# A change to a kernel

A Trainium2 kernel in raw Bass. Each change is traced through the code before it is run; then its result is given, and at the end why.

## The inputs

From the reference program:

~~~python
kernel_name = 'mk_xattn_ffn_d2_seqx_r8_77e9d5'
~~~

The reference program's inputs, by name, type and shape:

~~~text
x: float32 [4, 256, 256]
itok_BxS_13_99985: int32 [4, 256]
ctx_2048: float32 [4, 256, 256]
L0_ffn_weight: bfloat16 [256, 256]
L1_xattn_Wq: float32 [256, 256]
L1_xattn_bq: float32 [256]
L1_xattn_Wkv: float32 [256, 512]
L1_xattn_bkv: float32 [512]
L1_xattn_Wp: float32 [256, 256]
L1_xattn_bp: float32 [256]
L1_ffn_weight: float32 [256, 256]
L1_ffn_bias: float32 [256]
~~~

## The kernel

This version passes the check below. Parts that the changes do not touch are left out, as marked.

~~~python
from contextlib import ExitStack
import concourse.bass as bass
from concourse import mybir
P = 128
F32 = mybir.dt.float32
BF16 = mybir.dt.bfloat16
I16 = mybir.dt.int16
I32 = mybir.dt.int32
F16 = mybir.dt.float16
ALU = mybir.AluOpType
ACT = mybir.ActivationFunctionType
AX = mybir.AxisListType
EPS = 1e-5
ROUND = 1.5 * 2.0 ** 23
E4M3_MAX = 448.0
E4M3_MIN_NORMAL = 2.0 ** -6
# ... lines 17 to 26 stand in the diff
HALF_UNIT = 2.0 ** 24
DIVIDE_AT = 8
def build(nc, x, tok, ctx_in, w8, wq, bq, wkv, bkv, wp, bp, wt, bt, scratch, out):
    T = x.shape[0] * x.shape[1]
    D = x.shape[2]
    NT = T // P
    NK = ctx_in.shape[0] * ctx_in.shape[1]
    KT = NK // P
    E = ctx_in.shape[0]
    C = D // P
    H = 16
    HD = D // H
    NP = H // 2
# ... lines 40 to 48 stand in the diff
        def sb(name, shape, dt=F32):
            return st.enter_context(nc.sbuf_tensor(name, shape, dt))
        def sem(name):
            return st.enter_context(nc.semaphore(name))
        xs = sb("xs", [P, NT, D])
        hs = sb("hs", [P, NT, D])
        tokens = sb("tokens", [P, NT], I32)
        tri = sb("tri", [P, P])
        colsum = sb("colsum", [E * NT, P])
# ... lines 58 to 63 stand in the diff
        expert = sb("expert", [P, 2, NT])
        is_main = sb("is_main", [P, NT])
        not_main = sb("not_main", [P, NT])
        extra = sb("extra", [P, E - 1, NT])
        clamped = sb("clamped", [P, E - 1])
        tile_expert = sb("tile_expert", [P, NT], I32)
# ... lines 70 to 72 left out
        token_of = sb("token_of", [P, NT], I32)
# ... lines 74 to 76 left out
        ctxT = sb("ctxT", [P, C, NK])
        wkv_s = sb("wkv_s", [P, C, 2 * D])
# ... lines 79 to 82 left out
        bkv_b = sb("bkv_b", [P, 2 * D])
# ... lines 84 to 86 left out
        identf = sb("identf", [P, P])
# ... lines 88 to 92 left out
        kv = sb("kv", [P, KT, 2 * D])
        kmax = sb("kmax", [P, KT, H])
        kscale = sb("kscale", [P, KT, H])
        kinv = sb("kinv", [P, KT, H])
        kq = sb("kq", [P, KT, H, HD])
        krest = sb("krest", [P, KT, H, HD])
        ksplit = sb("ksplit", [P, KT * H, 4, HD], BF16)
        keysT = sb("keysT", [P, NP, NK], BF16)
        vmax = sb("vmax", [P, D])
        vmaxT = sb("vmaxT", [P, C])
        vscT = sb("vscT", [P, C])
        vinvT = sb("vinvT", [P, C])
        vdiag = sb("vdiag", [P, C, P])
# ... lines 106 to 121 left out
        stats = sb("stats", [P, NT, 6])
        mv = sb("mv", [P, NT, 2])
        vareps = sb("vareps", [P, NT])
# ... lines 125 to 132 stand in the diff
        hmax1 = sb("hmax1", [P, 1])
        h1 = sb("h1", [1, 2])
# ... lines 135 to 138 left out
        NG = NT // G
        fe = sb("fe", [P, 2, G * D])
# ... lines 141 to 148 stand in the diff
        qinv = sb("qinv", [P, NT, H])
        qint = ksplit[:, :, :, :].rearrange("p (t h) s d -> p t h (s d)", h=H)
        qT = kv[:, :, :].bitcast(BF16).rearrange("p t (j q) -> p t j q", q=P)
# ... lines 152 to 156 left out
        probT = ksplit[:, :, :, :].rearrange("p a s d -> p (a s d)").bitcast(I16).rearrange(
# ... lines 158 to 160 left out
        att = krest[:, :, :, :].rearrange("p t h d -> p t (h d)")
        attT = sb("attT", [P, 2, 2 * C, P])
# ... lines 163 to 191 stand in the diff
        keys_turned = [sem(f"keys_turned{r}") for r in range(KT)]
        vmax_ready, vdiag_ready, vn_ready, vals_ready = sem("vmax_ready"), sem("vdiag_ready"), sem("vn_ready"), sem("vals_ready")
        scaled_wp = sem("scaled_wp")
        hmax_ready, hinv_ready, hdiv_ready = sem("hmax_ready"), sem("hinv_ready"), sem("hdiv_ready")
        h8_ready, h8T_full, h8T_ready = sem("h8_ready"), sem("h8T_full"), sem("h8T_ready")
        o8_full, o8_ready, x2_ready = sem("o8_full"), sem("o8_ready"), sem("x2_ready")
        h3T_full, h3T_ready, q_full, qraw_ready = sem("h3T_full"), sem("h3T_ready"), sem("q_full"), sem("qraw_ready")
        qinv_ready, qint_ready, qcopy_ready = sem("qinv_ready"), sem("qint_ready"), sem("qcopy_ready")
        qT_full, qT_by_act, qT_by_dve = sem("qT_full"), sem("qT_by_act"), sem("qT_by_dve")
        s_full, max_ready, scaled_max, bias_ready = sem("s_full"), sem("max_ready"), sem("scaled_max"), sem("bias_ready")
        exp_done, pv_done = sem("exp_done"), sem("pv_done")
        turned = [sem(f"turned{i}") for i in range(PAIRS)]
        qcur_ready, linv_ready, att_ready, x3b_ready = sem("qcur_ready"), sem("linv_ready"), sem("att_ready"), sem("x3b_ready")
        attT_full, attT_ready, proj_full = sem("attT_full"), sem("attT_ready"), sem("proj_full")
        h4T_full, h4T_ready, tern_full, x4_ready = sem("h4T_full"), sem("h4T_ready"), sem("tern_full"), sem("x4_ready")
        def pair_turned(eng, t, w):
            eng.wait_ge(turned[w % PAIRS], t * (16 * (NP // PAIRS)) + 16 * (w // PAIRS + 1))
        def prob_of(w):
            return (prob_low if w % PAIRS < 2 else prob_high)[:, w % 2, :]
        def before(t, u, d=1):
# ... lines 212 to 223 left out
                body(t, t % NS)
        job_list = [("main", t) for t in range(FIRST_MAINS)] + [("extra", e) for e in range(1, E)]
# ... lines 226 to 232 stand in the diff
        PRODUCT_BANKS = [0, 1, 6, 7]
        block = st.enter_context(nc.Block())
        @block.sync
        def _(sp):
            for g in range(2):
                sp.dma_start(ctx[:, 4 * g:4 * g + 4, :], ctx_v[:, 4 * g:4 * g + 4, :]).then_inc(ld_ctx[g], 16)
            sp.dma_start(wkv_s[:, :, :], wkv.rearrange("(c p) n -> p c n", p=P)).then_inc(ld_wkv, 16)
            sp.dma_start(w8_s[:, :, :], w8.rearrange("(c p) n -> p c n", p=P)).then_inc(ld_w8, 16)
            sp.dma_start(wt_s[:, :, :], wt.rearrange("(c p) n -> p c n", p=P)).then_inc(ld_wt, 16)
            sp.dma_start(wq_s[:, :, :], wq.rearrange("(c p) n -> p c n", p=P)).then_inc(ld_wq, 16)
# ... lines 243 to 252 stand in the diff
                sp.dma_start_transpose(keysT[:, :, r * P:(r + 1) * P],
                                       ksplit[:, r * H:(r + 1) * H, :, :].rearrange("p a s d -> p (a s d)")).then_inc(
                                           keys_turned[r], 16)
            def attention(t, k):
                for w in range(NP):
                    sp.wait_ge(exp_done, count(t, 2 * w + 1))
                    if not (first_tile(t) and w < PAIRS):
                        sp.wait_ge(pv_done, count(*before(t, 2 * w + 1, 2 * PAIRS)))
                    sp.dma_start_transpose(probT[:, w % PAIRS, :, :], prob_of(w)).then_inc(turned[w % PAIRS], 16)
            sp.wait_ge(qT_full, NT)
            tiles(sp, attention)
        @block.gpsimd
        def _(pool):
            n = [0]
            def step(ins):
                n[0] += 1
                ins.then_inc(pool_done, 1)
                pool.wait_ge(pool_done, n[0])
            g = nc.gpsimd
            g.memset(identf[:, :], 0.0).then_inc(consts, 1)
# ... lines 273 to 277 left out
            for m in (identf, identb):
                g.affine_select(out=m[:, :], in_=m[:, :], compare_op=ALU.not_equal, fill=1.0, base=0,
# ... lines 280 to 295 stand in the diff
                if signal is None:
# ... lines 297 to 305 stand in the diff
                g.tensor_copy(extra_h[:, e, :], hs[:, b, :]).then_inc(extra_ready, 1)
                g.tensor_copy(extra_mask[:, e:e + 1], extra[:, e, b].unsqueeze(1)).then_inc(extra_ready, 1)
            g.memset(ksplit[:, :, PARTS, :], 0.0).then_inc(consts, 1)
            k3 = krest[:, :, :, :].rearrange("p r h d -> p (r h) d")
            pool.wait_ge(kround, 2)
            g.tensor_tensor(krest[:, :, :, :], kq[:, :, :, :],
                            kscale[:, :, :].unsqueeze(3).broadcast_to([P, KT, H, HD]), ALU.mult).then_inc(kd_ready, 1)
            pool.wait_ge(khi, 2)
# ... lines 314 to 324 stand in the diff
            for k in range(2):
                pool.wait_ge(sums3_ready, k + 1)
                inverse_root(k * NT // 2, (k + 1) * NT // 2, rstd3)
            def exp_bias(t, u):
# ... lines 329 to 332 left out
                g.tensor_scalar(ebias[:, slot], nmax[:, slot], qcur[:, u:u + 1], LN255,
                                ALU.mult, ALU.add).then_inc(bias_ready, 1)
            def attention(t, k):
# ... lines 336 to 339 left out
                for u in range(H):
                    exp_bias(t, u)
                    if u == H // 2:
                        g.tensor_tensor(xs[:, t, :], xs[:, t, :], bp_b[:, :], ALU.add).then_inc(x3b_ready, 1)
# ... lines 344 to 346 left out
            def fourth_root(g2):
                pool.wait_ge(sums4_ready, g2 + 1)
                inverse_root(G * g2, G * g2 + G, rstd4)
            def scatter_output(g2):
                pool.wait_ge(x4_ready, g2 + 1)
                for t in range(G * g2, G * g2 + G):
# ... lines 353 to 359 stand in the diff
            fourth_root(3)
            for g2 in range(1, NG):
                scatter_output(g2)
            pool.wait_ge(stored, 16 * NT)
        @block.scalar
# ... lines 365 to 387 stand in the diff
                             scale=rstd[:, t:t + 1]).then_inc(h2_ready, 1)
            def key_parts(s):
                k3 = krest[:, :, :, :].rearrange("p r h d -> p (r h) d")
                for i, (need, done) in enumerate(((kd_ready, khi), (krest1, kmid))):
                    if s - KEY_PARTS[i] in (0, 1):
                        rows = slice((s - KEY_PARTS[i]) * KT * H // 2, (s - KEY_PARTS[i] + 1) * KT * H // 2)
                        act.wait_ge(need, 1)
# ... lines 395 to 409 stand in the diff
            a.activation(warm[:, 1:2], half[:, 0:1], ACT.Exp).then_inc(act_done, 1)
            act.wait_ge(hinv_ready, 1)
            for g in range(NG):
                hg = hs[:, G * g:G * g + G, :].rearrange("p t d -> p (t d)")
                a.activation(hg, hg, ACT.Copy, scale=hinv[:, 0:1]).then_inc(hdiv_ready, 1)
# ... lines 415 to 420 left out
            def scale_o8(g):
# ... lines 422 to 424 left out
                a.activation(o8[:, g % 2, :], ps[:, g % 2, :], ACT.Copy, scale=sab[:, 0:1]).then_inc(o8_ready, 1)
# ... lines 426 to 430 left out
            def copy_group(g, full, dst, bank, free_after, signal):
                act.wait_ge(full, g + 1)
# ... lines 433 to 447 left out
            def head_exp(t, k, u):
# ... lines 449 to 452 left out
                a.activation(prob_of(w)[:, (u % 2) * NK:(u % 2 + 1) * NK], score_banks(k, u), ACT.Exp,
                             bias=ebias[:, u % 4:u % 4 + 1], scale=qscale[:, t, u:u + 1],
# ... lines 455 to 472 left out
        def _(dve):
            v = nc.vector
            n = [0]
            def step(ins):
                n[0] += 1
                ins.then_inc(dve_done, 1)
                dve.wait_ge(dve_done, n[0])
            dve.wait_ge(ld_tok, 16)
# ... lines 481 to 484 left out
            for e in range(1, E - 1):
                v.tensor_tensor(mask[:, e, :], ge[:, e - 1, :], ge[:, e, :], ALU.subtract)
            v.tensor_copy(mask[:, E - 1, :], ge[:, E - 2, :]).then_inc(mask_ready, 1)
            dve.wait_ge(colsum_full, 1)
            v.tensor_copy(colsum[:, :], ps[0:E * NT, 4, 0:P]).then_inc(colsum_ready, 1)
            dve.wait_ge(ranks_full, 1)
# ... lines 491 to 503 stand in the diff
            step(v.tensor_tensor(not_main[:, :], expert[:, 0, :], expert[:, 1, :], ALU.not_equal))
            step(v.tensor_copy(start_tile[:, :], clamped[:, :]))
            for e in range(1, E):
                v.scalar_tensor_tensor(extra[:, e - 1, :], expert[:, 0, :], float(e), not_main[:, :],
# ... lines 508 to 516 stand in the diff
                dve.wait_ge(wide_full, wide_uses[0])
            def wide_free(ins):
                ins.then_inc(wide_used, 1)
                dve.wait_ge(wide_used, wide_uses[0])
            def fp8_round(t, e, q, signal):
                step(v.tensor_scalar(e.bitcast(I32), t.bitcast(I32), 0x7F800000, None, ALU.bitwise_and))
                step(v.tensor_scalar(e, e, E4M3_MIN_NORMAL, E4M3_ROUND, ALU.max, ALU.mult))
                step(v.tensor_tensor(t, t, e, ALU.add))
                v.tensor_tensor(q, t, e, ALU.subtract).then_inc(signal, 1)
            def weights(r):
                if r == 0:
                    dve.wait_ge(ld_w8, 16)
                    v.tensor_reduce(wamax[:, :], w8_s[:, :, :], AX.XY, ALU.max,
                                    apply_absolute_value=True).then_inc(w_ready, 1)
                if r == 1:
                    wide_wait()
                    wide_free(v.tensor_reduce(w1[:, 0:1], ps[0:1, 5, 0:P], AX.X, ALU.max))
                    v.tensor_scalar(w1[:, 1:2], w1[:, 0:1], 1.0 / E4M3_MAX, 1e-12, ALU.mult, ALU.max).then_inc(w_ready, 1)
                if r == 3:
                    wide_wait()
                    wide_free(v.tensor_copy(w8scale[:, :], ps[:, 5, 0:1]))
                    step(v.reciprocal(w8inv[:, :], w8scale[:, :]))
                    step(v.tensor_scalar(w8t[:, :], w8_s[:, :, :].rearrange("p c n -> p (c n)"), w8inv[:, 0:1], None, ALU.mult))
                    fp8_round(w8t[:, :], w8e[:, :], w8q[:, :, :].rearrange("p c n -> p (c n)"), w_ready)
# ... lines 541 to 582 stand in the diff
                    wide_wait()
                    wide_free(v.tensor_reduce(vmaxT[:, :], ps[:, 7, 0:D].rearrange("p (c q) -> p c q", c=C),
                                              AX.X, ALU.max))
                    step(v.tensor_scalar(vscT[:, :], vmaxT[:, :], 1.0 / 127.0, 1e-8, ALU.mult, ALU.max))
                    step(v.reciprocal(vinvT[:, :], vscT[:, :]))
# ... lines 588 to 594 stand in the diff
                    step(v.tensor_scalar(thr[:, :], thr[:, :], 1.0 / D, 0.7, ALU.mult, ALU.mult))
                    for c in range(C):
                        last = v.tensor_scalar(wlow[:, c, :], wt_s[:, c, :], nthr[:, c:c + 1], None, ALU.is_lt)
                    step(last)
                    for c in range(C):
# ... lines 600 to 614 stand in the diff
                dve.wait_ge(h2_ready, t + 1)
# ... lines 616 to 627 stand in the diff
                kind, which = job_list[j]
                if kind == "extra":
                    dve.wait_ge(extra_ready, 2 * which)
                    row, rows_mask = xs[:, first_tiles[which - 1], :], extra_mask[:, which - 1:which]
                else:
                    row, rows_mask = xs[:, which, :], is_main[:, which:which + 1]
                v.scalar_tensor_tensor(row, y, rows_mask, row, ALU.mult, ALU.add).then_inc(y_added, 1)
                dve.wait_ge(y_added, j + 1)
            def second_sums(t):
                step(v.bn_stats(stats[:, t, :], xs[:, t, :]))
                v.bn_aggr(mv[:, t, :], stats[:, t, :]).then_inc(sums2_ready, 1)
            dve.wait_ge(sched_ready, 1)
            first_tiles = [dve.value_load(start_tile[0:1, e:e + 1], min_val=0, max_val=NT - 1) for e in range(E - 1)]
            for s in range(JOBS + 2):
# ... lines 642 to 648 left out
                    largest_h(t)
# ... lines 650 to 655 stand in the diff
            wide_free(v.tensor_reduce(h1[:, 0:1], ps[0:1, 7, 0:P], AX.X, ALU.max))
            v.tensor_scalar(h1[:, 1:2], h1[:, 0:1], 1.0 / E4M3_MAX, 1e-12, ALU.mult, ALU.max).then_inc(hmax_ready, 1)
            wide_wait()
            wide_free(v.tensor_copy(hscale[:, :], ps[:, 7, 0:1]))
            v.tensor_tensor(sab[:, :], hscale[:, :], w8scale[:, :], ALU.mult)
            v.reciprocal(hinv[:, :], hscale[:, :]).then_inc(hinv_ready, 1)
# ... lines 662 to 721 left out
            for k in range(2):
# ... lines 723 to 729 left out
                part = slice(k * h2, (k + 1) * h2)
# ... lines 731 to 795 left out
        def _(pe):
# ... lines 797 to 800 left out
            pairs = E * NT
            m.matmul(ps[0:pairs, 4, 0:P], masks, onesf[:, :], start=True, stop=True).then_inc(colsum_full, 1)
            m.matmul(ps[:, 5, 0:pairs], tri[:, :], masks, start=True, stop=False)
            pe.wait_ge(colsum_ready, 1)
# ... lines 805 to 817 stand in the diff
                    pe.wait_ge(w_ready, 1)
                    pe.wait_ge(sched_ready, 1)
                    m.transpose(wide[0:1, 0:P], wamax[:, 0:1], identf[:, :]).then_inc(wide_full, 1)
                if r == 2:
                    pe.wait_ge(w_ready, 2)
                    pe.wait_ge(wide_used, 1)
# ... lines 824 to 878 stand in the diff
                        for i in range(C):
# ... lines 880 to 914 stand in the diff
            pe.wait_ge(hmax_ready, NT + 2)
            pe.wait_ge(wide_used, 7)
            m.matmul(ps[:, 7, 0:1], onesf[0:1, :], h1[:, 1:2], start=True, stop=True).then_inc(wide_full, 1)
            pe.wait_ge(wide_used, 8)
# ... lines 919 to 961 left out
            def scores(t, k, u):
                if not (first_tile(t) and u < NS):
                    pe.wait_ge(exp_done, count(*before(t, u, NS)))
                bank = 2 * score_buffer(k, u)
# ... lines 966 to 1046 left out
def kernel(**inputs):
# ... lines 1048 to 1058 left out
    scratch = nc.dram_tensor("scratch", (shape[0] * shape[1], shape[2] + 1), mybir.dt.float32, kind="Internal").ap()
# ... lines 1060 to 1062 left out
~~~

## The check

Each version is built for the chip and then run in the instruction-level simulator with its race detector on. The run must end, and the outputs must be finite and agree with the reference within bounds. A version can fail by a data race, a semaphore race, a deadlock, NaN or inf, wrong values, a read of memory that it has not written, or a refusal by the build. The simulator fills memory that was never written with NaN and refuses most reads of bytes that still belong to an earlier tile.

## Change 1, to the kernel above

~~~diff
--- before.py
+++ after.py
@@ -17,10 +17,12 @@
 E4M3_ROUND = 1.5 * 2.0 ** 20
 LN255 = 5.541263545158426
 VOCAB = 12500
-FIRST_MAINS = 3
+FIRST_MAINS = 5
+EARLY_NORMS = 3
+ROOT_GROUPS = ((0, 1), (1, 3), (3, 5), (5, 7), (7, 8))
 QT_BY_DVE = (5, 7)
-KEY_PARTS = (4, 6)
-NORM_AT = 4
+KEY_PARTS = (8, 11)
+KV_FIRST = 5
 PARTS = 3
 PAIRS = 4
 WEIGH_LAG = 6
@@ -40,9 +42,8 @@
     PER = VOCAB // E
     SCALE = 1.0 / HD ** 0.5
     assert (T, D, NK, E) == (1024, 256, 1024, 4)
-    x_v = x.rearrange("b s d -> (b s) d").rearrange("(p t) d -> p t d", t=NT)
+    x_rows = x.rearrange("b s d -> (b s) d")
     out_rows = out.rearrange("b s d -> (b s) d")
-    sorted_v = scratch.rearrange("(t p) d -> p t d", p=P)
     tok_v = tok.rearrange("b s -> (b s)").rearrange("(p t) -> p t", t=NT)
     ctx_v = ctx_in.rearrange("e r d -> (e r) d").rearrange("(r p) d -> p r d", p=P)
     with ExitStack() as st:
@@ -58,6 +59,15 @@
         ranks = sb("ranks", [P, E, NT])
         dest_f = sb("dest_f", [P, NT])
         dest = sb("dest", [P, NT], I32)
+        dest_lane = sb("dest_lane", [P, NT], I32)
+        dest_tile = sb("dest_tile", [P, NT], I32)
+        token_f = sb("token_f", [P, NT])
+        lane = sb("lane", [P, P], I32)
+        id_parts_i = sb("id_parts_i", [P, NT, 2, NT], I32)
+        id_parts = sb("id_parts", [P, NT, 2, NT])
+        at_lane = sb("at_lane", [P, NT, P], BF16)
+        at_tile = sb("at_tile", [P, NT, NT])
+        ids = sb("ids", [P, NT, 2, NT], BF16)
         starts = sb("starts", [P, E])
         rowid_i = sb("rowid_i", [P, 2, NT], I32)
         rowid = sb("rowid", [P, 2, NT])
@@ -125,8 +135,8 @@
         rstd = sb("rstd", [P, NT])
         nmr = sb("nmr", [P, NT])
         hT = sb("hT", [P, 2, 2 * C, P])
-        zz = sb("zz", [P, 2, D])
         sig = sb("sig", [P, 2, D])
+        square = sb("square", [P, 2, D])
         gu = sb("gu", [P, 2, D])
         guT = sb("guT", [P, 2, C, P])
         hmax = sb("hmax", [P, NT])
@@ -141,8 +151,6 @@
         h8 = sb("h8", [P, 2, G * D], BF16)
         h8T = sb("h8T", [P, 2, G * C, P], BF16)
         o8 = sb("o8", [P, 2, G * D], BF16)
-        record = ksplit[:, :, :, :].rearrange("p a s d -> p (a s d)").bitcast(F32)[:, 0:NT * (D + 1)].rearrange(
-            "p (t d) -> p t d", d=D + 1)
         qraw = kq
         qmax = sb("qmax", [P, NT, H])
         qscale = sb("qscale", [P, NT, H])
@@ -163,29 +171,30 @@
         x4 = vq
         ps = st.enter_context(nc.psum_tensor("ps", [P, 8, 512], F32))
         TRB = [4, 5]
-        KVB = [6, 7, 2, 3]
+        KVB = [6, 7]
         NS = 3
         PV_BANKS = [6, 7, 6]
         ld_ctx = [sem("ld_ctx0"), sem("ld_ctx1")]
-        ld_x, ld_tok, ld_wkv, ld_bkv = sem("ld_x"), sem("ld_tok"), sem("ld_wkv"), sem("ld_bkv")
+        ld_tok, ld_wkv, ld_bkv = sem("ld_tok"), sem("ld_wkv"), sem("ld_bkv")
         ld_w8, ld_wt, ld_wq, ld_wp, ld_b = sem("ld_w8"), sem("ld_wt"), sem("ld_wq"), sem("ld_wp"), sem("ld_b")
-        scattered, ld_sorted, ld_order = sem("scattered"), sem("ld_sorted"), sem("ld_order")
+        gathered = [sem(f"gathered{t}") for t in range(NT)]
         stored = sem("stored")
         consts, idents = sem("consts"), sem("idents")
         dve_done, act_done, pool_done = sem("dve_done"), sem("act_done"), sem("pool_done")
         mask_ready, colsum_full, colsum_ready = sem("mask_ready"), sem("colsum_full"), sem("colsum_ready")
-        ranks_full, dest_ready, rowid_ready = sem("ranks_full"), sem("dest_ready"), sem("rowid_ready")
+        ranks_full, rowid_ready, ids_ready = sem("ranks_full"), sem("rowid_ready"), sem("ids_ready")
+        tokens_full, token_ready = sem("tokens_full"), sem("token_ready")
         sched_ready, extra_ready = sem("sched_ready"), sem("extra_ready")
-        ctxT_full, ctxT_by_dve, ctxT_by_act = sem("ctxT_full"), sem("ctxT_by_dve"), sem("ctxT_by_act")
+        ctxT_full, ctxT_ready = sem("ctxT_full"), sem("ctxT_ready")
         kv_full, kv_ready = sem("kv_full"), sem("kv_ready")
         wide_full, wide_used = sem("wide_full"), sem("wide_used")
         w_ready = sem("w_ready")
-        sums1_ready, rstd_ready, h_ready = sem("sums1_ready"), sem("rstd_ready"), sem("h_ready")
+        sums1_ready, rstd_ready, h_ready, h_late = sem("sums1_ready"), sem("rstd_ready"), sem("h_ready"), sem("h_late")
         sums2_ready, rstd2, h2_ready = sem("sums2_ready"), sem("rstd2"), sem("h2_ready")
         sums3_ready, rstd3, h3_ready = sem("sums3_ready"), sem("rstd3"), sem("h3_ready")
         sums4_ready, rstd4, h4_ready = sem("sums4_ready"), sem("rstd4"), sem("h4_ready")
         hT_full, hT_ready, z_full = sem("hT_full"), sem("hT_ready"), sem("z_full")
-        sig_ready, gu_ready, guT_full, guT_ready = sem("sig_ready"), sem("gu_ready"), sem("guT_full"), sem("guT_ready")
+        gates_ready, gu_ready, guT_full, guT_ready = sem("gates_ready"), sem("gu_ready"), sem("guT_full"), sem("guT_ready")
         y_full, y_added = sem("y_full"), sem("y_added")
         kround, kd_ready, krest1 = sem("kround"), sem("kd_ready"), sem("krest1")
         khi, kmid, klo = sem("khi"), sem("kmid"), sem("klo")
@@ -226,7 +235,12 @@
         job_list += [("main", t) for t in range(FIRST_MAINS, NT)]
         JOBS = len(job_list)
         def sums_step(t):
-            return FIRST_MAINS + E + 1 + t // 2 if t <= FIRST_MAINS else t + E + 1
+            return FIRST_MAINS + E + t // 2
+        def wait_h(eng, t):
+            if t < EARLY_NORMS:
+                eng.wait_ge(h_ready, t + 1)
+            else:
+                eng.wait_ge(h_late, t - EARLY_NORMS + 1)
         def tiles_at(step):
             return [t for t in range(NT) if sums_step(t) == step]
         TURN_BANKS = [4, 5, 2, 3]
@@ -243,10 +257,6 @@
             sp.dma_start(wp_s[:, :, :], wp.rearrange("(c p) n -> p c n", p=P)).then_inc(ld_wp, 16)
             for b_s, b in ((bq_b, bq), (bp_b, bp), (bt_b, bt)):
                 sp.dma_start(b_s[:, :], b.partition_broadcast(P)).then_inc(ld_b, 16)
-            sp.wait_ge(scattered, 16 * NT)
-            sp.dma_start(xs[:, :, :], sorted_v[:, :, 0:D]).then_inc(ld_sorted, 16)
-            sp.dma_start(token_of[:, :].unsqueeze(2), sorted_v[:, :, D:D + 1].bitcast(I32),
-                         allow_slow_non_contiguous=True).then_inc(ld_order, 16)
             sp.wait_ge(consts, 6)
             sp.wait_ge(klo, 1)
             for r in range(KT):
@@ -280,16 +290,17 @@
                                 pattern=[[-1, P]], channel_multiplier=1).then_inc(idents, 1)
             g.affine_select(out=tri[:, :], in_=onesf[:, :], compare_op=ALU.is_gt, fill=0.0, base=0,
                             pattern=[[1, P]], channel_multiplier=-1).then_inc(idents, 1)
-            g.iota(record[:, :, D:D + 1].bitcast(I32), [[1, NT]], base=0, channel_multiplier=NT).then_inc(rowid_ready, 1)
+            g.iota(lane[:, :], [[1, P]], base=0, channel_multiplier=0).then_inc(rowid_ready, 1)
+            g.iota(id_parts_i[:, :, 0, :], [[0, NT], [0, NT]], base=0, channel_multiplier=NT).then_inc(rowid_ready, 1)
+            g.iota(id_parts_i[:, :, 1, :], [[1, NT], [0, NT]], base=0, channel_multiplier=0).then_inc(rowid_ready, 1)
             g.iota(rowid_i[:, 0, :], [[P, NT]], base=0, channel_multiplier=1).then_inc(rowid_ready, 1)
             g.iota(rowid_i[:, 1, :], [[P, NT]], base=0, channel_multiplier=0).then_inc(rowid_ready, 1)
-            pool.wait_ge(rowid_ready, 3)
+            pool.wait_ge(rowid_ready, 5)
+            g.tensor_copy(id_parts[:, :, :, :], id_parts_i[:, :, :, :]).then_inc(rowid_ready, 1)
             g.tensor_copy(rowid[:, :, :], rowid_i[:, :, :]).then_inc(rowid_ready, 1)
-            pool.wait_ge(dest_ready, 1)
-            pool.wait_ge(ld_x, 16)
-            for t in range(NT):
-                g.indirect_dma_start(scratch, bass.IndirectOffsetOnAxis(ap=dest[:, t:t + 1], axis=0),
-                                     record[:, t, :], None).then_inc(scattered, 16)
+            def gather(t):
+                g.indirect_dma_start(xs[:, t, :], None, x_rows,
+                                     bass.IndirectOffsetOnAxis(ap=token_of[:, t:t + 1], axis=0)).then_inc(gathered[t], 16)
             def inverse_root(lo, hi, signal=None):
                 step(g.tensor_scalar(vareps[:, lo:hi], mv[:, lo:hi, 1], EPS, None, ALU.add))
                 root = g.tensor_tensor(rstd[:, lo:hi], vareps[:, lo:hi], half[:, 0:hi - lo], ALU.pow)
@@ -297,9 +308,24 @@
                     step(root)
                 else:
                     root.then_inc(signal, 1)
-            pool.wait_ge(sums1_ready, 1)
-            inverse_root(0, NT, rstd_ready)
-            pool.wait_ge(h_ready, NT)
+            def first_root(lo, hi):
+                pool.wait_ge(sums1_ready, hi)
+                if lo < EARLY_NORMS:
+                    inverse_root(lo, hi, rstd_ready)
+                    return
+                inverse_root(lo, hi)
+                for t in range(lo, hi):
+                    root = g.tensor_scalar(nmr[:, t:t + 1], mv[:, t, 0:1], rstd[:, t:t + 1], -1.0, ALU.mult, ALU.mult)
+                root.then_inc(rstd_ready, 1)
+            pool.wait_ge(token_ready, 1)
+            for t in range(3):
+                gather(t)
+            for k, (lo, hi) in enumerate(ROOT_GROUPS):
+                first_root(lo, hi)
+                for t in range(2 * k + 3, min(2 * k + 5, NT)):
+                    gather(t)
+            for t in range(NT):
+                wait_h(pool, t)
             pool.wait_ge(sched_ready, 1)
             for e in range(E - 1):
                 b = pool.value_load(start_tile[0:1, e:e + 1], min_val=0, max_val=NT - 1)
@@ -314,11 +340,12 @@
             g.tensor_tensor(k3, k3, ksplit[:, :, 0, :], ALU.subtract).then_inc(krest1, 1)
             pool.wait_ge(kmid, 2)
             g.tensor_tensor(ksplit[:, :, 2, :], k3, ksplit[:, :, 1, :], ALU.subtract).then_inc(klo, 1)
-            for t in range(NT):
-                pool.wait_ge(sums2_ready, t + 1)
-                inverse_root(t, t + 1)
-                g.tensor_scalar(nmr[:, t:t + 1], mv[:, t, 0:1], rstd[:, t:t + 1], -1.0,
-                                ALU.mult, ALU.mult).then_inc(rstd2, 1)
+            for t in range(0, NT, 2):
+                pool.wait_ge(sums2_ready, t + 2)
+                inverse_root(t, t + 2)
+                for i in range(t, t + 2):
+                    g.tensor_scalar(nmr[:, i:i + 1], mv[:, i, 0:1], rstd[:, i:i + 1], -1.0,
+                                    ALU.mult, ALU.mult).then_inc(rstd2, 1)
             pool.wait_ge(wide_used, 5)
             g.tensor_tensor(vq[:, :, :], kv[:, :, D:2 * D],
                             vinv[:, :].unsqueeze(1).broadcast_to([P, KT, D]), ALU.mult).then_inc(vn_ready, 1)
@@ -353,7 +380,6 @@
                     g.indirect_dma_start(out_rows, bass.IndirectOffsetOnAxis(ap=token_of[:, t:t + 1], axis=0),
                                          x4[:, t, :], None).then_inc(stored, 16)
             fourth_root(0)
-            pool.wait_ge(ld_order, 16)
             fourth_root(1)
             fourth_root(2)
             scatter_output(0)
@@ -365,23 +391,33 @@
         def _(act):
             a = nc.scalar
             act.dma_start(tokens[:, :], tok_v).then_inc(ld_tok, 16)
-            act.dma_start(record[:, :, 0:D], x_v).then_inc(ld_x, 16)
             act.dma_start(bkv_b[:, :], bkv.partition_broadcast(P)).then_inc(ld_bkv, 16)
             act.wait_ge(consts, 5)
             a.activation(warm[:, 0:1], half[:, 0:1], ACT.Sigmoid).then_inc(act_done, 1)
             for g in range(2):
-                act.wait_ge(ctxT_full, 2 * g + 2)
-                a.copy(ctxT[:, 1, 512 * g:512 * g + 512], ps[:, 2 * g + 1, :]).then_inc(ctxT_by_act, 1)
+                for c in range(C):
+                    act.wait_ge(ctxT_full, 2 * g + c + 1)
+                    a.copy(ctxT[:, c, 512 * g:512 * g + 512], ps[:, 2 * g + c, :]).then_inc(ctxT_ready, 1)
             def copy_hT(j):
                 act.wait_ge(hT_full, j + 1)
                 if j >= 2:
                     act.wait_ge(z_full, j - 1)
                 a.copy(hT[:, j % 2, 0:C, :], ps[:, TRB[0], 0:D].rearrange("p (c q) -> p c q", c=C)).then_inc(hT_ready, 1)
+            def gates(j):
+                act.wait_ge(z_full, j + 1)
+                if j >= 2:
+                    act.wait_ge(gu_ready, j - 1)
+                a.activation(sig[:, j % 2, :], ps[:, j % 2, 0:D], ACT.Sigmoid).then_inc(gates_ready, 1)
+                a.activation(square[:, j % 2, :], ps[:, j % 2, 0:D], ACT.Square).then_inc(gates_ready, 1)
             def copy_guT(j):
                 act.wait_ge(guT_full, j + 1)
                 if j >= 2:
                     act.wait_ge(y_full, j - 1)
                 a.copy(guT[:, j % 2, :, :], ps[:, TRB[1], 0:D].rearrange("p (c q) -> p c q", c=C)).then_inc(guT_ready, 1)
+            def first_norm(t):
+                act.wait_ge(rstd_ready, [k for k, (lo, hi) in enumerate(ROOT_GROUPS) if lo <= t < hi][0] + 1)
+                a.activation(hs[:, t, :], xs[:, t, :], ACT.Identity, bias=nmr[:, t:t + 1],
+                             scale=rstd[:, t:t + 1]).then_inc(h_late, 1)
             def second_norm(t):
                 act.wait_ge(rstd2, t + 1)
                 a.activation(hs[:, t, :], xs[:, t, :], ACT.Identity, bias=nmr[:, t:t + 1],
@@ -395,15 +431,16 @@
                         a.copy(ksplit[:, rows, i, :], k3[:, rows, :]).then_inc(done, 1)
             copy_hT(0)
             for s in range(JOBS + 3):
-                if s + 1 < JOBS:
+                if 1 <= s and s + 1 < JOBS:
                     copy_hT(s + 1)
                 if s < JOBS:
-                    act.wait_ge(z_full, s + 1)
-                    if s >= 2:
-                        act.wait_ge(gu_ready, s - 1)
-                    a.activation(sig[:, s % 2, :], ps[:, s % 2, 0:D], ACT.Sigmoid).then_inc(sig_ready, 1)
+                    gates(s)
+                if s == 0:
+                    copy_hT(1)
                 if 1 <= s <= JOBS:
                     copy_guT(s - 1)
+                for t in ((3,), (4,), (5, 6, 7))[s - 1] if 1 <= s <= 3 else ():
+                    first_norm(t)
                 key_parts(s)
                 for t in tiles_at(s - 1):
                     second_norm(t)
@@ -491,13 +528,25 @@
             step(v.tensor_tensor(ranks[:, :, :], ps[:, 5, 0:E * NT].rearrange("p (e t) -> p e t", e=E), mask[:, :, :],
                                  ALU.mult))
             step(v.tensor_reduce(dest_f[:, :], ranks[:, :, :].rearrange("p e t -> p t e"), AX.X, ALU.add))
-            v.tensor_copy(dest[:, :], dest_f[:, :]).then_inc(dest_ready, 1)
+            step(v.tensor_copy(dest[:, :], dest_f[:, :]))
+            v.tensor_scalar(dest_tile[:, :], dest[:, :], P.bit_length() - 1, None, ALU.arith_shift_right).then_inc(dve_done, 1)
+            n[0] += 1
+            step(v.tensor_scalar(dest_lane[:, :], dest[:, :], P - 1, None, ALU.bitwise_and))
+            dve.wait_ge(rowid_ready, 7)
+            step(v.tensor_tensor(at_tile[:, :, :], lane[:, 0:NT].unsqueeze(1).broadcast_to([P, NT, NT]),
+                                 dest_tile[:, :].unsqueeze(2).broadcast_to([P, NT, NT]), ALU.is_equal))
+            v.tensor_tensor(ids[:, :, :, :], at_tile[:, :, :].unsqueeze(2).broadcast_to([P, NT, 2, NT]),
+                            id_parts[:, :, :, :], ALU.mult).then_inc(ids_ready, 1)
+            v.tensor_tensor(at_lane[:, :, :], lane[:, :].unsqueeze(1).broadcast_to([P, NT, P]),
+                            dest_lane[:, :].unsqueeze(2).broadcast_to([P, NT, P]), ALU.is_equal).then_inc(ids_ready, 1)
             step(v.tensor_copy(starts[:, :], ps[:, 5, E * NT:E * NT + E]))
-            dve.wait_ge(rowid_ready, 4)
             step(v.tensor_scalar(expert[:, :, :], rowid[:, :, :], starts[:, 1:2], None, ALU.is_ge))
             for e in range(2, E):
                 step(v.scalar_tensor_tensor(expert[:, :, :], rowid[:, :, :], starts[:, e:e + 1], expert[:, :, :],
                                             ALU.is_ge, ALU.add))
+            dve.wait_ge(tokens_full, 1)
+            step(v.tensor_reduce(token_f[:, :], ps[:, 4, 0:2 * NT].rearrange("p (i t) -> p t i", i=2), AX.X, ALU.add))
+            v.tensor_copy(token_of[:, :], token_f[:, :]).then_inc(token_ready, 1)
             v.tensor_tensor(is_main[:, :], expert[:, 0, :], expert[:, 1, :], ALU.is_equal)
             v.tensor_copy(tile_expert[:, :], expert[:, 1, :])
             v.tensor_scalar(clamped[:, :], starts[:, 1:E], float(T - 1), None, ALU.min)
@@ -508,9 +557,6 @@
                                        ALU.is_equal, ALU.mult)
             v.tensor_scalar(start_tile[:, :], start_tile[:, :], P.bit_length() - 1, None,
                             ALU.arith_shift_right).then_inc(sched_ready, 1)
-            for g in range(2):
-                dve.wait_ge(ctxT_full, 2 * g + 1)
-                v.tensor_copy(ctxT[:, 0, 512 * g:512 * g + 512], ps[:, 2 * g, :]).then_inc(ctxT_by_dve, 1)
             wide_uses = [0]
             def wide_wait():
                 wide_uses[0] += 1
@@ -541,42 +587,71 @@
                 if r == KT - 1:
                     wide_wait()
                     wide_free(v.tensor_copy(w8T[:, :, :].rearrange("p c n -> p (c n)"),
-                                            ps[:, 5, :].bitcast(BF16)[:, 0:C * D]))
-            def first_norm_sums():
-                dve.wait_ge(ld_sorted, 16)
-                for t in range(NT):
-                    v.bn_stats(stats[:, t, :], xs[:, t, :]).then_inc(dve_done, 1)
-                n[0] += NT
-                dve.wait_ge(dve_done, n[0])
-                for t in range(NT):
-                    last = v.bn_aggr(mv[:, t, :], stats[:, t, :])
-                last.then_inc(sums1_ready, 1)
-            dve.wait_ge(ld_bkv, 16)
-            for r in range(KT):
+                                            ps[:, 7, :].bitcast(BF16)[:, 0:C * D]))
+            def add_kv(r):
                 dve.wait_ge(kv_full, r + 1)
-                v.tensor_tensor(kv[:, r, :], ps[:, KVB[r % 4], :], bkv_b[:, :], ALU.add).then_inc(kv_ready, 1)
-                if r == NORM_AT:
-                    first_norm_sums()
-                weights(r)
-            dve.wait_ge(kv_ready, KT)
-            kk = kv[:, :, 0:D].rearrange("p r (h d) -> p r h d", d=HD)
-            dve.wait_ge(rstd_ready, 1)
-            for t in range(NT):
+                v.tensor_tensor(kv[:, r, :], ps[:, KVB[r % 2], :], bkv_b[:, :], ALU.add).then_inc(kv_ready, 1)
+            def first_sums(t):
+                dve.wait_ge(gathered[t], 16)
+                step(v.bn_stats(stats[:, t, :], xs[:, t, :]))
+                v.bn_aggr(mv[:, t, :], stats[:, t, :]).then_inc(sums1_ready, 1)
+            def first_norm(t):
+                dve.wait_ge(rstd_ready, 1 if t == 0 else 2)
                 v.tensor_scalar(hs[:, t, :], xs[:, t, :], mv[:, t, 0:1], rstd[:, t:t + 1],
                                 ALU.subtract, ALU.mult).then_inc(h_ready, 1)
+            weights(0)
+            dve.wait_ge(ld_bkv, 16)
+            add_kv(0)
+            add_kv(1)
+            first_sums(0)
+            weights(1)
+            add_kv(2)
+            first_sums(1)
+            first_norm(0)
+            add_kv(3)
+            first_sums(2)
+            weights(3)
+            first_norm(1)
+            first_norm(2)
+            add_kv(4)
+            kk = kv[:, :, 0:D].rearrange("p r (h d) -> p r h d", d=HD)
             def background(s):
-                if s == 0:
+                if s <= 4:
+                    first_sums(s + EARLY_NORMS)
+                if s < KT - KV_FIRST:
+                    add_kv(s + KV_FIRST)
+                if s == 5:
+                    weights(KT - 1)
+                if s == 3:
+                    dve.wait_ge(kv_ready, KT)
                     step(v.tensor_reduce(kmax[:, :, :], kk, AX.X, ALU.max, apply_absolute_value=True))
                     step(v.tensor_scalar(kscale[:, :, :], kmax[:, :, :], 1.0 / 127.0, 1e-8, ALU.mult, ALU.max))
                     step(v.reciprocal(kinv[:, :, :], kscale[:, :, :]))
-                if s in (1, 2):
-                    part = slice((s - 1) * KT // 2, s * KT // 2)
+                if s in (4, 5):
+                    part = slice((s - 4) * KT // 2, (s - 3) * KT // 2)
                     step(v.tensor_tensor(kq[:, part, :, :], kk[:, part, :, :],
                                          kinv[:, part, :].unsqueeze(3).broadcast_to([P, KT // 2, H, HD]), ALU.mult))
                     k2 = kq[:, part, :, :].rearrange("p r h d -> p (r h d)")
                     v.tensor_scalar(k2, k2, ROUND, ROUND, ALU.add, ALU.subtract).then_inc(kround, 1)
-                if s in (3, 4):
-                    c = s - 3
+                if s in (7, 8):
+                    c = s - 7
+                    v.tensor_reduce(vmax[:, c * P:(c + 1) * P], kv[:, :, D + c * P:D + (c + 1) * P].rearrange("p r c -> p c r"),
+                                    AX.X, ALU.max, apply_absolute_value=True).then_inc(vmax_ready, 1)
+                if s == 6:
+                    weights(KT - 1)
+                if s == 3:
+                    dve.wait_ge(kv_ready, KT)
+                    step(v.tensor_reduce(kmax[:, :, :], kk, AX.X, ALU.max, apply_absolute_value=True))
+                    step(v.tensor_scalar(kscale[:, :, :], kmax[:, :, :], 1.0 / 127.0, 1e-8, ALU.mult, ALU.max))
+                    step(v.reciprocal(kinv[:, :, :], kscale[:, :, :]))
+                if s in (4, 5):
+                    part = slice((s - 4) * KT // 2, (s - 3) * KT // 2)
+                    step(v.tensor_tensor(kq[:, part, :, :], kk[:, part, :, :],
+                                         kinv[:, part, :].unsqueeze(3).broadcast_to([P, KT // 2, H, HD]), ALU.mult))
+                    k2 = kq[:, part, :, :].rearrange("p r h d -> p (r h d)")
+                    v.tensor_scalar(k2, k2, ROUND, ROUND, ALU.add, ALU.subtract).then_inc(kround, 1)
+                if s in (7, 8):
+                    c = s - 7
                     v.tensor_reduce(vmax[:, c * P:(c + 1) * P], kv[:, :, D + c * P:D + (c + 1) * P].rearrange("p r c -> p c r"),
                                     AX.X, ALU.max, apply_absolute_value=True).then_inc(vmax_ready, 1)
                 if s == 6:
@@ -588,7 +663,7 @@
                     for c in range(C):
                         last = v.tensor_scalar(vdiag[:, c, :], identf[:, :], vinvT[:, c:c + 1], None, ALU.mult)
                     last.then_inc(vdiag_ready, 1)
-                if s == 5:
+                if s == 6:
                     dve.wait_ge(ld_wt, 16)
                     step(v.tensor_reduce(thr[:, :], wt_s[:, :, :], AX.X, ALU.add, apply_absolute_value=True))
                     v.tensor_scalar(nthr[:, :], thr[:, :], 1.0 / D, -0.7, ALU.mult, ALU.mult)
@@ -600,15 +675,15 @@
                         last = v.scalar_tensor_tensor(wtern[:, c, :], wt_s[:, c, :], thr[:, c:c + 1], wlow[:, c, :],
                                                       ALU.is_gt, ALU.subtract)
                     last.then_inc(w_ready, 1)
-                if s == 9:
+                if s == JOBS + 1:
                     wide_wait()
                     wide_free(v.tensor_copy(vinv[:, :], ps[:, 7, 0:D]))
-                if s == 8:
+                if s == 11:
                     dve.wait_ge(ld_wp, 16)
                     for c in range(C):
                         last = v.tensor_scalar(wp_s[:, c, :], wp_s[:, c, :], vscT[:, c:c + 1], HALF_UNIT, ALU.mult, ALU.mult)
                     last.then_inc(scaled_wp, 1)
-                if s == JOBS + 1:
+                if s == JOBS + 2:
                     wide_wait()
                     wide_free(v.tensor_copy(wtT[:, :, :].rearrange("p c n -> p (c n)"), ps[:, 7, :]))
             def largest_h(t):
@@ -616,12 +691,10 @@
                 v.tensor_reduce(hmax[:, t:t + 1], hs[:, t, :], AX.X, ALU.max,
                                 apply_absolute_value=True).then_inc(hmax_ready, 1)
             def gate(j):
-                z = ps[:, j % 2, 0:D]
-                dve.wait_ge(sig_ready, j + 1)
-                step(v.tensor_tensor(zz[:, j % 2, :], z, sig[:, j % 2, :], ALU.mult))
+                dve.wait_ge(gates_ready, 2 * j + 2)
                 if j >= 2:
                     dve.wait_ge(guT_full, j - 1)
-                v.tensor_tensor(gu[:, j % 2, :], z, zz[:, j % 2, :], ALU.mult).then_inc(gu_ready, 1)
+                v.tensor_tensor(gu[:, j % 2, :], square[:, j % 2, :], sig[:, j % 2, :], ALU.mult).then_inc(gu_ready, 1)
             def add_expert(j):
                 y = ps[:, 2 + j % 2, 0:D]
                 dve.wait_ge(y_full, j + 1)
@@ -650,6 +723,7 @@
                 background(s)
             for t in tiles_at(JOBS) + tiles_at(JOBS + 1):
                 largest_h(t)
+            background(JOBS + 2)
             dve.wait_ge(hmax_ready, NT)
             v.tensor_reduce(hmax1[:, :], hmax[:, :], AX.X, ALU.max).then_inc(hmax_ready, 1)
             wide_wait()
@@ -805,13 +879,20 @@
             m.matmul(ps[:, 5, 0:pairs], colsum[:, :], tri[0:pairs, 0:pairs], start=False, stop=True)
             m.matmul(ps[:, 5, pairs:pairs + E], colsum[:, :], tri[0:pairs, 0:pairs:NT], start=True,
                      stop=True).then_inc(ranks_full, 1)
-            for g in range(2):
+            def turn_ctx(g):
                 pe.wait_ge(ld_ctx[g], 16)
                 for c in range(C):
                     for r in range(4):
                         last = m.transpose(ps[:, 2 * g + c, r * P:(r + 1) * P], ctx[:, 4 * g + r, c * P:(c + 1) * P],
                                            identf[:, :])
                     last.then_inc(ctxT_full, 1)
+            turn_ctx(0)
+            pe.wait_ge(ids_ready, 2)
+            for t in range(NT):
+                last = m.matmul(ps[:, 4, 0:2 * NT], at_lane[:, t, :], ids[:, t, :, :].rearrange("p i t -> p (i t)"),
+                                start=(t == 0), stop=(t == NT - 1))
+            last.then_inc(tokens_full, 1)
+            turn_ctx(1)
             def weights(r):
                 wide = ps[:, 5, :]
                 if r == 1:
@@ -824,55 +905,80 @@
                     m.matmul(wide[:, 0:1], onesf[0:1, :], w1[:, 1:2], start=True, stop=True).then_inc(wide_full, 1)
                 if r == KT - 1:
                     pe.wait_ge(w_ready, 3)
+                    pe.wait_ge(kv_ready, KT)
                     pe.wait_ge(wide_used, 2)
                     for c in range(C):
                         for i in range(C):
-                            last = m.transpose(wide.bitcast(BF16)[:, i * D + c * P:i * D + (c + 1) * P],
+                            last = m.transpose(ps[:, 7, :].bitcast(BF16)[:, i * D + c * P:i * D + (c + 1) * P],
                                                w8q[:, c, i * P:(i + 1) * P], identb[:, :])
                     last.then_inc(wide_full, 1)
-            pe.wait_ge(ctxT_by_dve, 2)
-            pe.wait_ge(ctxT_by_act, 2)
             pe.wait_ge(ld_wkv, 16)
-            for r in range(KT):
-                if r >= 4:
-                    pe.wait_ge(kv_ready, r - 3)
+            def keys_values(r):
+                pe.wait_ge(ctxT_ready, 4 if r >= 4 else 2)
+                if r >= 2:
+                    pe.wait_ge(kv_ready, r - 1)
                 for c in range(C):
-                    last = m.matmul(ps[:, KVB[r % 4], :], ctxT[:, c, r * P:(r + 1) * P], wkv_s[:, c, :],
+                    last = m.matmul(ps[:, KVB[r % 2], :], ctxT[:, c, r * P:(r + 1) * P], wkv_s[:, c, :],
                                     start=(c == 0), stop=(c == C - 1))
                 last.then_inc(kv_full, 1)
-                weights(r)
             def expert_hT(j):
                 kind, which = job_list[j]
                 if kind == "extra":
                     pe.wait_ge(extra_ready, 2 * which - 1)
                     h = extra_h[:, which - 1, :]
                 else:
-                    pe.wait_ge(h_ready, which + 1)
+                    wait_h(pe, which)
                     h = hs[:, which, :]
                 if j >= 1:
                     pe.wait_ge(hT_ready, j)
                 for c in range(C):
                     last = m.transpose(ps[:, TRB[0], c * P:(c + 1) * P], h[:, c * P:(c + 1) * P], identf[:, :])
                 last.then_inc(hT_full, 1)
-            def expert_product(j, bank, lhs, full):
+            def expert_of(j):
                 kind, which = job_list[j]
-                e = which if kind == "extra" else tile_experts[which]
+                return which if kind == "extra" else tile_experts[which]
+            def expert_z(j):
+                pe.wait_ge(hT_ready, j + 1)
+                if j >= 2:
+                    pe.wait_ge(gates_ready, 2 * (j - 1))
                 for c in range(C):
-                    last = m.matmul(ps[:, bank, 0:D], lhs[:, c, :], ctxT_e[:, c, e, :], start=(c == 0), stop=(c == C - 1))
-                last.then_inc(full, 1)
+                    last = m.matmul(ps[:, j % 2, 0:D], hT[:, j % 2, c, :], ctxT_e[:, c, expert_of(j), :],
+                                    start=(c == 0), stop=(c == C - 1))
+                last.then_inc(z_full, 1)
+            def expert_gu(j):
+                pe.wait_ge(gu_ready, j + 1)
+                if j >= 1:
+                    pe.wait_ge(guT_ready, j)
+                else:
+                    pe.wait_ge(wide_used, 2)
+                for c in range(C):
+                    last = m.transpose(ps[:, TRB[1], c * P:(c + 1) * P], gu[:, j % 2, c * P:(c + 1) * P], identf[:, :])
+                last.then_inc(guT_full, 1)
+            def expert_y(j):
+                pe.wait_ge(guT_ready, j + 1)
+                if j >= 2:
+                    pe.wait_ge(y_added, j - 1)
+                for c in range(C):
+                    last = m.matmul(ps[:, 2 + j % 2, 0:D], guT[:, j % 2, c, :], ctxT_e[:, c, expert_of(j), :],
+                                    start=(c == 0), stop=(c == C - 1))
+                last.then_inc(y_full, 1)
             def background(s):
-                if s == 5:
+                if s < KT - KV_FIRST:
+                    keys_values(s + KV_FIRST)
+                if s == 4:
+                    weights(KT - 1)
+                if s == 9:
                     pe.wait_ge(vmax_ready, 2)
                     for c in range(C):
                         last = m.transpose(ps[:, 7, c * P:(c + 1) * P], vmax[:, c * P:(c + 1) * P], identf[:, :])
                     last.then_inc(wide_full, 1)
-                if s == 7:
+                if s == 11:
                     pe.wait_ge(vdiag_ready, 1)
                     pe.wait_ge(wide_used, 4)
                     for c in range(C):
                         last = m.matmul(ps[:, 7, c * P:(c + 1) * P], onesf[:, :], vdiag[:, c, :], start=True, stop=True)
                     last.then_inc(wide_full, 1)
-                if s == JOBS + 1:
+                if s == JOBS + 2:
                     pe.wait_ge(w_ready, 4)
                     pe.wait_ge(wide_used, 5)
                     for c in range(C):
@@ -880,35 +986,28 @@
                             last = m.transpose(ps[:, 7, i * D + c * P:i * D + (c + 1) * P],
                                                wtern[:, c, i * P:(i + 1) * P], identf[:, :])
                     last.then_inc(wide_full, 1)
-            def expert_gu(j):
-                pe.wait_ge(gu_ready, j + 1)
-                if j >= 1:
-                    pe.wait_ge(guT_ready, j)
-                else:
-                    pe.wait_ge(wide_used, 3)
-                for c in range(C):
-                    last = m.transpose(ps[:, TRB[1], c * P:(c + 1) * P], gu[:, j % 2, c * P:(c + 1) * P], identf[:, :])
-                last.then_inc(guT_full, 1)
+            for r in range(KV_FIRST - 1):
+                keys_values(r)
+                if r in (1, 2):
+                    weights(r)
             ctxT_e = ctxT[:, :, :].rearrange("p c (e d) -> p c e d", e=E)
             pe.wait_ge(sched_ready, 1)
             tile_experts = [pe.value_load(tile_expert[0:1, t:t + 1], min_val=0, max_val=E - 1) for t in range(NT)]
             expert_hT(0)
+            keys_values(KV_FIRST - 1)
             for s in range(JOBS + 2):
+                if 1 <= s and s + 1 < JOBS:
+                    expert_hT(s + 1)
                 if s < JOBS:
-                    pe.wait_ge(hT_ready, s + 1)
-                    if s >= 2:
-                        pe.wait_ge(gu_ready, s - 1)
-                    expert_product(s, s % 2, hT[:, s % 2, 0:C, :], z_full)
+                    expert_z(s)
+                if s == 0:
+                    expert_hT(1)
                 if 1 <= s <= JOBS:
                     expert_gu(s - 1)
-                if s + 1 < JOBS:
-                    expert_hT(s + 1)
                 if s >= 2:
-                    pe.wait_ge(guT_ready, s - 1)
-                    if s >= 4:
-                        pe.wait_ge(y_added, s - 3)
-                    expert_product(s - 2, 2 + s % 2, guT[:, s % 2, :, :], y_full)
+                    expert_y(s - 2)
                 background(s)
+            background(JOBS + 2)
             pe.wait_ge(hmax_ready, NT + 1)
             pe.wait_ge(wide_used, 6)
             m.transpose(ps[0:1, 7, 0:P], hmax1[:, 0:1], identf[:, :]).then_inc(wide_full, 1)
~~~

### Trace

1. The diff, hunk by hunk.
- Constants: `FIRST_MAINS = 5`, `EARLY_NORMS`, `ROOT_GROUPS`, `KEY_PARTS = (8, 11)`, `KV_FIRST = 5`.
- The scatter and reload through `scratch` goes. New SBUF buffers include `lane`, `ids`, `at_lane`, `at_tile` and `square`. New semaphores are `gathered[t]`, `h_late`, `gates_ready`, `tokens_full`, `token_ready`, `ids_ready` and `ctxT_ready`.
- `KVB` shrinks to banks 6 and 7. `sums_step` is `9 + t // 2`. `wait_h` splits the tiles over `h_ready` and `h_late`.
- Pool: iotas, `gather`, `first_root` in five groups, the `wait_h` loop before the extras, second roots in pairs.
- Act: ctxT copies, `gates`, `first_norm` for tiles 3 to 7.
- DVE: token ids, `first_sums`, and a new `background` schedule that holds several blocks twice.
- PE: the token matmul in bank 4, w8 transposes in bank 7, and a step order with `expert_hT(s + 1)` before `expert_z(s)`.

2. Token ids. The lane part is 8p, at most 1016, and the tile part is 0 to 7. A multiple of 8 up to 127 * 8 needs seven significant bits, so BF16 holds it exactly. `at_lane` is one-hot, and both matmul operands are BF16. The seven `rowid_ready` increments (five iotas, two copies) match `dve.wait_ge(rowid_ready, 7)`. Bank 4 is free because PE has waited `colsum_ready`, which follows the read of colsum.

3. Does bank 4 keep its tokens until they are read? `expert_hT(0)` writes TRB[0] = 4 after `pe.wait_ge(sched_ready, 1)`. The DVE reduction into `token_f` has a `step` before that signal, so the order holds.

4. Prologue. PE runs keys_values 0, 1, weights(1), 2, weights(2), 3. DVE runs weights(0), add_kv(0), add_kv(1), first_sums(0), weights(1), add_kv(2), and so on.
- keys_values(2) needs `kv_ready` 1, and weights(2) needs `w_ready` 2, given by DVE weights(1) once `wide_full` is 1.
- DVE `first_norm(0)` needs `rstd_ready` 1, from Pool on `sums1_ready` 1.
- keys_values(4) follows `expert_hT(0)`, which needs h_ready 1, and that precedes DVE add_kv(4).
Every wait here has an earlier source.

5. Who signs off tiles 3 to 7? DVE has `if s <= 4: first_sums(s + EARLY_NORMS)`, so tile 3 at s=0, 4 at s=1, 5 at s=2, 6 at s=3 and 7 at s=4. Pool waits `sums1_ready` for `hi`: 5 for (3,5), 7 for (5,7), 8 for (7,8). The fifth `rstd_ready` therefore needs DVE `background(4)`.

6. Act. The tuple gives tile 3 at s=1, tile 4 at s=2, and 5, 6, 7 at s=3. Tile 3 needs `rstd_ready` 3, hence DVE `background(1)`, and `gates(1)` was issued earlier in that Act step. Tile 7 needs `rstd_ready` 5, so Act at s=3 stops until DVE `background(4)`.

7. Job list: j = 0 to 4 are mains, 5 to 7 are extras, 8 to 10 are mains 5 to 7, and JOBS = 11. At PE step s=4, `if 1 <= s and s + 1 < JOBS: expert_hT(s + 1)` runs first. Job 5 is ("extra", 1), so it waits `extra_ready` for 1. Pool makes that increment only after `for t in range(NT): wait_h(pool, t)`, which includes `h_late` >= 5, that is, tile 7 normalised.

8. Does DVE need anything from PE step 4 before `background(4)`? The DVE loop is `for s in range(JOBS + 2)`, s = 0 to 12, with `background(s)` printed as the last line of the body. The calls to `gate` and `add_expert` stand in left-out lines. Their placement is bounded by what is printed: PE issues y(j) at step j + 2 and y(10) at s=12. DVE's loop also ends at s=12, and only `largest_h` and `background(JOBS + 2)` follow before the h scale. The schedule of `second_sums` agrees: tile 7 is job 10, and `sums_step(7)` is 12. So `add_expert(s - 2)` fits, which puts `add_expert(2)` ahead of `background(4)`.

9. `add_expert(2)` waits `y_full` >= 3. At s=4 PE calls `expert_y(2)` after `expert_hT(5)`, `expert_z(4)` and `expert_gu(3)`. The cycle is:
- DVE waits y_full 3 before `background(4)`;
- PE waits extra_ready 1 before y(2);
- Pool waits h_late 5 before the extras (and `sums1_ready` 8 before that);
- Act waits rstd_ready 5 for tile 7;
- rstd_ready 5 waits for `first_sums(7)` in DVE `background(4)`.
If `gate(4)` also precedes `background(4)`, it waits `gates_ready` 10 from Act step 4, behind the blocked tile 7, which makes a second cycle. Semaphore timing cannot open either one.

10. The doubled blocks. At s=3 the kmax, kscale and kinv block runs twice, each operation with `step`, and writes the same values. At s=4 the kq block runs twice and gives `kround` 2 with only the first half of `kq` made. Pool's `pool.wait_ge(kround, 2)` would then release a read of all of `kq`, unordered with the s=5 writes. That lies behind `background(4)`, so the cycle of step 9 comes first.

11. Should the run get further, DVE calls `weights(KT - 1)` at s=5 (use 3) and again at s=6 (use 4). The fourth `wide_full` comes from PE at s=9, after `pe.wait_ge(vmax_ready, 2)`, and DVE gives `vmax_ready` only at s=7 and 8. The vmaxT read also stays under `if s == 6`. This is a second deadlock, entirely in printed lines.

12. Banks before s=4. keys_values(7) uses bank 7 after kv_ready 6. `expert_y(0)` writes bank 2 after PE waited `ctxT_ready` 4. z(0) in bank 0 comes after the same wait. No conflict shows.

13. Weighing. The cycle at step 4 is met first on every schedule with the forced placement of `add_expert`. The `kq` race is second, and would come first only if the hidden DVE lines differed. The doubled `weights(KT - 1)` stops DVE in any case. The forecast is a hang.

Verdict before the run: it deadlocks (chance of passing: 2 in 100).

### Result

The version deadlocked.

~~~text
DeadlockException: Deadlock detected!
simulate(): machine quiescent with 9 timeline(s) still parked — deadlock:
  Core 0: PL waits for DVE, DVE waits for ACT, ACT waits for PL.
  Core 0: PL is stuck at I-332 (TensorScalarPtr, kernel.py:305): sums1_ready (Sem141) is 7 and must be >= 8. DVE I-1646 (BNStatsAggregate, kernel.py:597) would add 1, but comes 5 instructions after I-1638, where DVE is stuck.
  Core 0: DVE is stuck at I-1638 (EventSemaphore, just before kernel.py:697): gates_ready (Sem157) is 8 and must be >= 10. ACT I-979 (Activation, kernel.py:410) would add 1, but comes 4 instructions after I-973, where ACT is stuck; 13 more instructions would add to it.
  Core 0: ACT is stuck at I-973 (Activation, kernel.py:419): rstd_ready (Sem142) is 4 and must be >= 5. PL I-336 (TensorScalarPtr, kernel.py:318) would add 1, but comes 2 instructions after I-332, where PL is stuck.
  Core 0: SP is stuck at I-63 (EventSemaphore, just before kernel.py:263): consts (Sem119) is 5 and must be >= 6. PL I-413 (Memset, kernel.py:334) would add 1, but comes 28 instructions after I-332, where PL is stuck.
  Core 0: PE is stuck at I-2663 (EventSemaphore, just before kernel.py:935): extra_ready (Sem133) is 0 and must be >= 1. PL I-355 (TensorCopy, kernel.py:332) would add 1, but comes 11 instructions after I-332, where PL is stuck; 5 more instructions w
~~~

## Trying a fix

Step 9's second cycle: DVE lacks gates_ready 10, ACT rstd_ready 5, PL sums1_ready 8, given after `gate(4)`. Tile 7's sums belong in `background(3)`. Steps 10 and 11 name doubled blocks; the `vmax` block at s=7 and 8 is doubled too. `KEY_PARTS` also puts kmid 2 at Act step 12, yet `second_norm(0)` at 10 needs it through rstd2.

~~~diff
--- before.py
+++ after.py
@@ -22,5 +22,5 @@
 ROOT_GROUPS = ((0, 1), (1, 3), (3, 5), (5, 7), (7, 8))
 QT_BY_DVE = (5, 7)
-KEY_PARTS = (8, 11)
+KEY_PARTS = (7, 9)
 KV_FIRST = 5
 PARTS = 3
@@ -617,6 +617,8 @@
             kk = kv[:, :, 0:D].rearrange("p r (h d) -> p r h d", d=HD)
             def background(s):
-                if s <= 4:
+                if s <= 3:
                     first_sums(s + EARLY_NORMS)
+                if s == 3:
+                    first_sums(NT - 1)
                 if s < KT - KV_FIRST:
                     add_kv(s + KV_FIRST)
@@ -638,22 +640,5 @@
                     v.tensor_reduce(vmax[:, c * P:(c + 1) * P], kv[:, :, D + c * P:D + (c + 1) * P].rearrange("p r c -> p c r"),
                                     AX.X, ALU.max, apply_absolute_value=True).then_inc(vmax_ready, 1)
-                if s == 6:
-                    weights(KT - 1)
-                if s == 3:
-                    dve.wait_ge(kv_ready, KT)
-                    step(v.tensor_reduce(kmax[:, :, :], kk, AX.X, ALU.max, apply_absolute_value=True))
-                    step(v.tensor_scalar(kscale[:, :, :], kmax[:, :, :], 1.0 / 127.0, 1e-8, ALU.mult, ALU.max))
-                    step(v.reciprocal(kinv[:, :, :], kscale[:, :, :]))
-                if s in (4, 5):
-                    part = slice((s - 4) * KT // 2, (s - 3) * KT // 2)
-                    step(v.tensor_tensor(kq[:, part, :, :], kk[:, part, :, :],
-                                         kinv[:, part, :].unsqueeze(3).broadcast_to([P, KT // 2, H, HD]), ALU.mult))
-                    k2 = kq[:, part, :, :].rearrange("p r h d -> p (r h d)")
-                    v.tensor_scalar(k2, k2, ROUND, ROUND, ALU.add, ALU.subtract).then_inc(kround, 1)
-                if s in (7, 8):
-                    c = s - 7
-                    v.tensor_reduce(vmax[:, c * P:(c + 1) * P], kv[:, :, D + c * P:D + (c + 1) * P].rearrange("p r c -> p c r"),
-                                    AX.X, ALU.max, apply_absolute_value=True).then_inc(vmax_ready, 1)
-                if s == 6:
+                if s == 10:
                     wide_wait()
                     wide_free(v.tensor_reduce(vmaxT[:, :], ps[:, 7, 0:D].rearrange("p (c q) -> p c q", c=C),
~~~

`first_sums(7)` now precedes `gate(4)`; its gather needs only `sums1_ready` 5, reached in `background(1)`. One copy of each block remains, so `kround` 2 covers both halves. The vmaxT read at 10 lies between PE's steps 9 and 11, keeping wide uses 1 to 8 paired. `KEY_PARTS` (7, 9) gives kmid 2 at Act step 10, before `second_norm(0)`. The risk is a buffer reuse in left-out attention lines that relied on the old schedule; a pass is likely. Chance of passing: 80 in 100.

The patched version passed the check.

The pass confirms the four edits together; no run tested the move of `first_sums(7)`, the duplicates, the vmaxT move or `KEY_PARTS` alone, and the patched version was not run on a chip. The patch cures the fault. It gives up the one-tile spacing of the sums, as tiles 6 and 7 now share `background(3)`, and the later key-part steps. By the printed gather order, `background(2)` could hold `first_sums(6)` and then `first_sums(7)` too; tile 7 alone may not go ahead of tile 6, since Pool takes `sums1_ready` 7 to mean that tile 6 is summed. The call of `gate(4)` is in a left-out line.

## Why change 1 failed

An in-order queue must not hold the producer of a wait behind work that depends on that wait; the rule comes from the code's order on each queue. Before the change, `first_norm_sums` made all the sums ahead of the job loop. A chip would be harmed: no increment can meet these waits, and the Trainium skill (Debugging Trainium Hangs) names unsatisfiable semaphore waits as a cause of hangs.

The trace in hindsight. Steps 5 and 6 decided it, with step 9's second cycle. Steps 8 and 9 inferred the DVE loop's call order from left-out lines; the result settles that `gate(4)` precedes `background(4)`, while the `y_full` 3 cycle is not run. PE's stop bears out step 7. Steps 10 and 11, the early `kround` 2 and the fourth `wide_full` wait, are sound by the code and not run; the patched version has neither. The trace did not follow `KEY_PARTS` to Pool, where the wait for `kmid` 2 stands ahead of every `rstd2`; that deadlock too follows from the printed lines and was never reached.

To carry over. When work is moved between engines in a software-pipelined loop, for each wait that stops an in-order queue, find the producing step and check that it needs nothing queued behind that wait, here `first_sums(7)` behind `gate(4)`.
